# First version of a whole two-layer graph network in raw Bass: a dense count matrix from sorted edges, three GCN convolutions, a top-32 neighbour layer and two layer norms

A Trainium2 kernel in raw Bass, reviewed for correctness before it was run.

## The reference

~~~python
import numpy as np
import jax
import jax.numpy as jnp
def _softmax(x, axis=-1):
    return jax.nn.softmax(x, axis=axis)
def _gelu(x):
    return jax.nn.gelu(x, approximate=True)
def _silu(x):
    return jax.nn.silu(x)
def _sigmoid(x):
    return jax.nn.sigmoid(x)
def _layernorm(x, axis=-1, eps=1e-05):
    m = jnp.mean(x, axis=axis, keepdims=True)
    v = jnp.var(x, axis=axis, keepdims=True)
    return (x - m) / jnp.sqrt(v + eps)
def _scatter_add(tgt, idx, src, axis=0):
    return tgt.at[idx].add(src)
def _segment_sum(src, seg, n):
    return jax.ops.segment_sum(src, seg, n)
kernel_name = 'mk_gnn_resnorm_d2_gnn_r32_5ad928'
def setup_inputs(seed: int=0):
    np.random.seed(seed)
    _w = jnp.asarray
    def _rec_inputs():
        import jax
        import jax.numpy as jnp
        _gk = jax.random.key(seed)
        x = -0.0002117 + 1 * jax.random.normal(jax.random.fold_in(_gk, 1), (3125, 256), jnp.float32)
        src = jax.random.randint(jax.random.fold_in(_gk, 2), (50000,), 0, 3125, jnp.int32)
        dst = jnp.minimum((3125 * jax.random.uniform(jax.random.fold_in(_gk, 3), (50000,)) ** 2.0).astype(jnp.int32), 99999)
        _o = jnp.argsort(dst, stable=True)
        src = src[_o]
        dst = dst[_o]
        return (x, src, dst)
    x, src, dst = _rec_inputs()
    def _L0_gnn_setup():
        import jax, jax.numpy as jnp
        import numpy as np
        N_NODES = 3125
        N_EDGES = 50000
        D = 256
        def _gcn_conv(x, src, dst, W, b, n):
            xw = x @ W
            ones = jnp.ones(dst.shape, dtype=xw.dtype)
            deg = jax.ops.segment_sum(ones, dst, num_segments=n) + 1.0
            dinv = jax.lax.rsqrt(deg)
            coef = dinv[src] * dinv[dst]
            msg = xw[src] * coef[:, None]
            agg = jax.ops.segment_sum(msg, dst, num_segments=n)
            self_loop = (dinv * dinv)[:, None] * xw
            return agg + self_loop + b
        key = jax.random.key(seed)
        ks = jax.random.split(key, 8)
        scale = 1.0 / np.sqrt(D)
        x = jax.random.normal(ks[0], (N_NODES, D), dtype=jnp.float32)
        edge_index = jax.random.randint(ks[1], (2, N_EDGES), 0, N_NODES, dtype=jnp.int64)
        W1 = jax.random.normal(ks[2], (D, D), dtype=jnp.float32) * scale
        b1 = jnp.zeros((D,), dtype=jnp.float32)
        W2 = jax.random.normal(ks[3], (D, D), dtype=jnp.float32) * scale
        b2 = jnp.zeros((D,), dtype=jnp.float32)
        W3 = jax.random.normal(ks[4], (D, D), dtype=jnp.float32) * scale
        b3 = jnp.zeros((D,), dtype=jnp.float32)
        return {'x': x, 'edge_index': edge_index, 'W1': W1, 'b1': b1, 'W2': W2, 'b2': b2, 'W3': W3, 'b3': b3}
    _L0_gnn_all = _L0_gnn_setup()
    _L0_gnn_in = {k: v for k, v in _L0_gnn_all.items() if k in ('W1', 'b1', 'W2', 'b2', 'W3', 'b3')}
    del _L0_gnn_all
    def _L1_gnn_setup():
        import jax, jax.numpy as jnp
        import numpy as np
        N = 3125
        E = 50000
        IN_FEATS = 256
        OUT_FEATS = 256
        MAXK = 32
        def _maxk(x, k):
            _, idx = jax.lax.top_k(x, k)
            rows = jnp.arange(x.shape[0])[:, None]
            mask = jnp.zeros_like(x).at[rows, idx].set(1.0)
            return x * mask
        key = jax.random.key(seed)
        k1, k2, k3, k4, k5 = jax.random.split(key, 5)
        feat = jax.random.normal(k1, (N, IN_FEATS), dtype=jnp.float32)
        W_self = jax.random.normal(k2, (IN_FEATS, OUT_FEATS), dtype=jnp.float32) * (1.0 / np.sqrt(IN_FEATS))
        W_neigh = jax.random.normal(k3, (IN_FEATS, OUT_FEATS), dtype=jnp.float32) * (1.0 / np.sqrt(IN_FEATS))
        src = jax.random.randint(k4, (E,), 0, N, dtype=jnp.int64)
        dst = jax.random.randint(k5, (E,), 0, N, dtype=jnp.int64)
        return {'feat': feat, 'W_self': W_self, 'W_neigh': W_neigh, 'src': src, 'dst': dst}
    _L1_gnn_all = _L1_gnn_setup()
    _L1_gnn_in = {k: v for k, v in _L1_gnn_all.items() if k in ('W_self', 'W_neigh')}
    del _L1_gnn_all
    return {'x': x, 'src': src, 'dst': dst, 'L0_gnn_W1': _L0_gnn_in['W1'], 'L0_gnn_b1': _L0_gnn_in['b1'], 'L0_gnn_W2': _L0_gnn_in['W2'], 'L0_gnn_b2': _L0_gnn_in['b2'], 'L0_gnn_W3': _L0_gnn_in['W3'], 'L0_gnn_b3': _L0_gnn_in['b3'], 'L1_gnn_W_self': _L1_gnn_in['W_self'], 'L1_gnn_W_neigh': _L1_gnn_in['W_neigh']}
def reference(x, src, dst, L0_gnn_W1, L0_gnn_b1, L0_gnn_W2, L0_gnn_b2, L0_gnn_W3, L0_gnn_b3, L1_gnn_W_self, L1_gnn_W_neigh):
    import jax
    import jax.numpy as jnp
    def _L0_gnn_ref(x, edge_index, W1, b1, W2, b2, W3, b3):
        import jax, jax.numpy as jnp
        import numpy as np
        N_NODES = 3125
        N_EDGES = 50000
        D = 256
        def _gcn_conv(x, src, dst, W, b, n):
            xw = x @ W
            ones = jnp.ones(dst.shape, dtype=xw.dtype)
            deg = jax.ops.segment_sum(ones, dst, num_segments=n) + 1.0
            dinv = jax.lax.rsqrt(deg)
            coef = dinv[src] * dinv[dst]
            msg = xw[src] * coef[:, None]
            agg = jax.ops.segment_sum(msg, dst, num_segments=n)
            self_loop = (dinv * dinv)[:, None] * xw
            return agg + self_loop + b
        src, dst = (edge_index[0], edge_index[1])
        n = x.shape[0]
        h = jax.nn.relu(_gcn_conv(x, src, dst, W1, b1, n))
        h = jax.nn.relu(_gcn_conv(h, src, dst, W2, b2, n))
        return _gcn_conv(h, src, dst, W3, b3, n)
    def _L1_gnn_ref(feat, W_self, W_neigh, src, dst):
        import jax, jax.numpy as jnp
        import numpy as np
        N = 3125
        E = 50000
        IN_FEATS = 256
        OUT_FEATS = 256
        MAXK = 32
        def _maxk(x, k):
            _, idx = jax.lax.top_k(x, k)
            rows = jnp.arange(x.shape[0])[:, None]
            mask = jnp.zeros_like(x).at[rows, idx].set(1.0)
            return x * mask
        n = feat.shape[0]
        h_self = feat @ W_self
        h_neigh = feat @ W_neigh
        h_sparse = _maxk(h_neigh, MAXK)
        msg = h_sparse[src]
        summed = jax.ops.segment_sum(msg, dst, num_segments=n)
        deg = jax.ops.segment_sum(jnp.ones((src.shape[0],), dtype=feat.dtype), dst, num_segments=n)
        neigh = summed / jnp.maximum(deg, 1.0)[:, None]
        return h_self + neigh
    edge_index = jnp.stack([src, dst])
    x = _layernorm(x + _L0_gnn_ref(x, edge_index, L0_gnn_W1, L0_gnn_b1, L0_gnn_W2, L0_gnn_b2, L0_gnn_W3, L0_gnn_b3), axis=-1)
    x = _layernorm(x + _L1_gnn_ref(x, L1_gnn_W_self, L1_gnn_W_neigh, src, dst), axis=-1)
    return x
_drawn_inputs = setup_inputs
def setup_inputs(seed=0):
    import zlib
    import numpy as np
    out = dict(_drawn_inputs(seed))
    spreads = {'L0_gnn_b1': (0.0, 0.1), 'L0_gnn_b2': (0.0, 0.1), 'L0_gnn_b3': (0.0, 0.1)}
    factors = {'L0_gnn_W1': 2.835}
    for name, (base, spread) in spreads.items():
        noise = np.random.default_rng([zlib.crc32(name.encode()), seed]).standard_normal(out[name].shape)
        drawn = base * np.exp(spread * noise) if base else spread * noise
        out[name] = jnp.asarray(drawn.astype(out[name].dtype))
    for name, factor in factors.items():
        out[name] = (out[name] * factor).astype(out[name].dtype)
    return out
~~~

## The kernel

A first version; none has passed the check yet.

The kernel turns the sorted edge list into a dense matrix `AT` of edge counts by one-hot matmuls over 352 (window, edge group) steps, and adds the identity for self loops. Every aggregation then becomes a matmul of `AT` with node features held as high and low fp16 parts. The first two convolutions run transposed, with bias and ReLU scaled by the square root of the degree. The third convolution and the neighbour mean run row-wise and end in residual plus layer norm, with five engines pipelined over seven chunks of up to four node tiles.

~~~python
import numpy as np
import concourse.bass as bass
from concourse import mybir
from concourse.alu_op_type import AluOpType as ALU
F32 = mybir.dt.float32
F16 = mybir.dt.float16
I32 = mybir.dt.int32
ACT = mybir.ActivationFunctionType
N = 3125
E = 50000
D = 256
TR = 125
NT = N // TR
HB = D // 128
WIN = 20
NW = -(-N // WIN)
AC = NW * WIN
GE = 256
NG = -(-E // GE)
GK = -(-NG // 128)
GL = NG - 128 * (GK - 1)
ELAST = E - GE * (NG - 1)
NS = NW + NG - 1
AHEAD = 3
RING = AHEAD + 1
NSP = NS + RING
UNROLL = 8
assert NS % UNROLL == 0 and E % 128 < 256 and GK == 2
NOWHERE = 40000
ROUND = 1.5 * 2 ** 23
CT = 4
CW = CT * TR
NC = 1 + (NT - 1) // CT
TOPK = 32
GONE = -3.0e38
def chunk(i):
    if isinstance(i, int) and i < 2:
        return (1, CT) if i == 0 else (0, 1)
    return CT * i - (CT - 1), CT
def first_of(i):
    if isinstance(i, int) and i < 2:
        return CT * i
    return CT * i - (CT - 1)
def gnn(nc, x, src, dst, w1, b1, w2, b2, w3, b3, wself, wneigh, out):
    def sb(name, shape, dt):
        return nc.alloc_sbuf_tensor(name, shape, dt).ap()
    def sem(name):
        return nc.alloc_semaphore(name)
    xparts_dram = [nc.dram_tensor(f"xparts{l}", (NT, TR, 2 * D), F16, kind="Internal").ap() for l in range(3)]
    base_dram = nc.dram_tensor("base", (NT, TR, D), F32, kind="Internal").ap()
    AT = sb("AT", [128, NT * AC], F16)
    X = sb("X", [128, NT * 2 * D], F16)
    S = sb("S", [128, 14 * D], F32)
    W = sb("W", [128, HB, 2 * D], F32)
    W3 = sb("W3", [128, HB, D], F32)
    DG = sb("DG", [128, CT * TR], F32)
    B12 = sb("B12", [128, 2, D], F32)
    B3 = sb("B3", [128, D], F32)
    ident = sb("ident", [128, 128], F32)
    ident16 = sb("ident16", [128, TR], F16)
    one16 = sb("one16", [128, 1], F16)
    one32 = sb("one32", [128, 1], F32)
    tabs = sb("tabs", [128, 8, NT], F32)
    deg, dinv, sdeg, rdeg, rneigh = (tabs[0:TR, i, :] for i in range(5))
    mhalf = tabs[0:TR, 5, :]
    phalf = tabs[0:TR, 6, :]
    steps_off = sb("steps_off", [1, NS], I32)
    stats = sb("stats", [128, CT, 6], F32)
    mv = sb("mv", [128, CT, 2], F32)
    rstd = sb("rstd", [128, CT], F32)
    top8 = sb("top8", [128, TOPK // 8, 8], F32)
    ATt = AT.rearrange("p (t c) -> p t c", t=NT)
    Xt = X.rearrange("p (t a d) -> p t a d", t=NT, a=2)
    St = S.rearrange("p (k d) -> p k d", d=D)
    DGt = DG.rearrange("p (j n) -> p j n", j=CT)
    keyhot = X[:, 0:RING * 2 * 500].rearrange("p (r h n) -> p r h n", r=RING, h=2)
    o = RING * 2 * 500
    lohot = X[:, o:o + RING * 2 * 126].rearrange("p (r h n) -> p r h n", r=RING, h=2)
    o += RING * 2 * 126
    counted = X[:, o:o + RING * 500].rearrange("p (r n) -> p r n", r=RING)
    o += RING * 500
    ints = X[:, o:o + 4 * 2 * GE].bitcast(I32).rearrange("p (q k e) -> p q k e", q=2, k=2)
    o += 4 * 2 * GE
    flts = X[:, o:o + 4 * 2 * GE].bitcast(F32).rearrange("p (q k e) -> p q k e", q=2, k=2)
    o += 4 * 2 * GE
    grouphot = X[:, o:o + 2 * NS].rearrange("p (k s) -> p k s", k=2)
    o += 2 * NS
    assert o <= NT * 2 * D
    KEYS = NT * WIN
    hi = X[:, 0:1024].bitcast(F32).rearrange("p (k e) -> p k e", k=2)
    wd = X[:, 1024:2048].bitcast(F32).rearrange("p (k e) -> p k e", k=2)
    q16 = X[:, 2048:2048 + 3 * 2 * GE].rearrange("p (q k e) -> p q k e", q=3, k=2)
    gcol16 = X[:, 3584:3584 + 256].rearrange("p (k m) -> p k m", k=2)
    assert 3840 <= RING * 2 * 500
    o = 0
    steptab = S[:, o:o + 4 * NSP].rearrange("p (q h s) -> p q h s", q=2, h=2)
    o += 4 * NSP
    iota_s = S[:, o:o + NS]
    o += NS
    bstep = S[:, o:o + NS]
    o += NS
    iota_key = S[:, o:o + KEYS // 2].bitcast(F16)
    o += KEYS // 2
    iota_lo = S[:, o:o + 64].bitcast(F16)
    o += 64
    lastd = S[:, o:o + 4].bitcast(I32)
    o += 4
    gend = S[:, o:o + 2]
    o += 2
    gprev = S[:, o:o + 2]
    o += 2
    gidx = S[:, o:o + 2]
    o += 2
    turn_lo = S[:, o:o + 2 * UNROLL].rearrange("p (h u) -> p h u", h=2)
    o += 2 * UNROLL
    tmpk = S[:, o:o + NS]
    o += NS
    assert o <= 14 * D, o
    P = nc.alloc_psum_tensor("P", [128, 8, 512], F32).ap()
    s_edges = sem("edges_loaded")
    s_prev = sem("previous_dst_loaded")
    s_wts = sem("weights_loaded")
    s_pc = sem("pool_constants_ready")
    s_dc = sem("dve_constants_ready")
    s_v = sem("dve_step_done")
    s_p = sem("pool_step_done")
    s_zero = sem("at_zeroed")
    s_sel = sem("edges_selected")
    s_tab = sem("step_tables_ready")
    s_key = sem("keyhot_ready")
    s_lo = sem("lohot_ready")
    s_turn = sem("turn_columns_copied")
    s_cnt = sem("window_counted")
    s_cp = sem("counted_copied")
    s_add = sem("counted_added")
    s_diag = sem("self_loops_added")
    s_drow = sem("degree_row_summed")
    s_dcp = sem("degree_row_copied")
    s_dcol = sem("degree_columns_ready")
    s_degc = sem("degrees_copied")
    s_pow = sem("degree_powers_ready")
    s_rd = sem("degree_tables_ready")
    s_xl = [sem(f"x_loaded{i}") for i in range(2)]
    s_xh = sem("x1_high_ready")
    s_x1 = sem("x1_parts_ready")
    s_aev = sem("chunk_evacuated")
    s_dg = sem("diagonals_ready")
    s_w1 = sem("w1_applied")
    s_h = sem("hidden_ready")
    s_wx = sem("next_operand_multiplied")
    s_ph = sem("high_parts_ready")
    s_pl = sem("low_parts_ready")
    s_st = sem("parts_stored")
    s_st3 = [sem(f"last_parts_stored{i}") for i in range(2)]
    s_used = sem("operand_tiles_used")
    s_re = [sem(f"operand_reloaded{i}") for i in range(NC)]
    s_xr = [sem(f"residual_loaded{i}") for i in range(2)]
    s_xb = sem("residual_and_bias_ready")
    s_mv = sem("mean_and_variance_ready")
    s_rs = sem("rstd_ready")
    s_ln = sem("normalised")
    s_tr = sem("x1_transposed")
    s_tc = sem("x1_transpose_copied")
    s_hh = sem("self_and_neighbour_ready")
    s_hn = sem("neighbour_copied")
    s_bs = sem("base_ready")
    s_bst = [sem(f"base_stored{i}") for i in range(2)]
    s_sp = sem("sparse_ready")
    s_wn = sem("neighbour_weights_loaded")
    s_nd = sem("self_loops_removed")
    s_topk = sem("topk_step_done")
    s_out = [sem(f"out_stored{i}") for i in range(2)]
    def edge_rows(a, k):
        n = 128 if k == 0 else GL - 1
        return a[128 * k * GE:(128 * k + n) * GE].rearrange("(g e) -> g e", e=GE), n
    def parts_rows(l, t0, nt):
        return xparts_dram[l][bass.ds(t0, nt), :, :].rearrange("t p e -> p t e")
    def tile_rows(a, t0, nt):
        return a[bass.ds(t0, nt), :, :].rearrange("t p d -> p t d")
    x_t = x.rearrange("(t p) d -> t p d", p=TR)
    out_t = out.rearrange("(t p) d -> t p d", p=TR)
    parts_out = S[:, 8 * D:12 * D].bitcast(F16).rearrange("p (j a d) -> p j a d", j=CT, a=2)
    aggT = St[:, 0:4, :].rearrange("p k d -> p (k d)")[:, 0:2 * CW].rearrange("p (h n) -> p h n", h=2)
    hT = St[:, 4:8, :].rearrange("p k d -> p (k d)")[:, 0:2 * CW].rearrange("p (h n) -> p h n", h=2)
    NXG = -(-NT // 4)
    def chunks(eng, step):
        for i in range(3):
            step(i, i)
        with eng.Fori(0, (NC - 3) // 2) as turn:
            step(2 * turn + 3, 3)
            step(2 * turn + 4, 4)
    def slot2(k, j):
        return (first_of(k) + j) % 2
    def ring_slots(k, nt):
        return St[0:TR, 4 * (k % 2):4 * (k % 2) + nt, :]
    def ring_tile(k, j):
        return St[0:TR, 4 * (k % 2) + j, :]
    last_parts = [St[0:TR, 8 + r, :].bitcast(F16).rearrange("p (a d) -> p a d", a=2) for r in range(2)]
    neigh_row = St[0:TR, 10, :]
    neigh_left = St[0:TR, 11, :]
    sparse_row = St[0:TR, 12, :]
    x1T = [DG[:, r * 2 * TR:(r + 1) * 2 * TR].rearrange("p (h n) -> p h n", h=2) for r in range(2)]
    def agg_bank(li, h):
        return P[:, 2 * (li % 2) + h, :]
    with nc.Block() as block:
        @block.sync
        def _(sp):
            for q, a in ((0, src), (1, dst)):
                rows, n = edge_rows(a, 0)
                sp.dma_start(ints[0:n, q, 0, :], rows).then_inc(s_edges, 16)
            sp.wait_ge(s_dc, 1)
            for q, a in ((0, src), (1, dst)):
                rows, n = edge_rows(a, 1)
                sp.dma_start(ints[0:n, q, 1, :], rows).then_inc(s_edges, 16)
                sp.dma_start(ints[n:n + 1, q, 1, 0:ELAST],
                             a[GE * (NG - 1):E].rearrange("(g e) -> g e", g=1)).then_inc(s_edges, 16)
            last = dst[0:(NG - 1) * GE].rearrange("(g e) -> g e", e=GE)[:, GE - 1:GE]
            sp.dma_start(lastd[1:128, 0:1], last[0:127, :],
                         allow_slow_non_contiguous=True).then_inc(s_prev, 16)
            sp.dma_start(lastd[0:GL, 1:2], last[127:NG - 1, :],
                         allow_slow_non_contiguous=True).then_inc(s_prev, 16)
            for a, dest in ((w1, W[:, :, 0:D]), (w2, W[:, :, D:2 * D]), (w3, W3[:, :, :])):
                sp.dma_start(dest, a.rearrange("(h p) d -> p h d", p=128)).then_inc(s_wts, 16)
            for a, dest in ((b1, B12[:, 0, :]), (b2, B12[:, 1, :]), (b3, B3[:, :])):
                sp.dma_start(dest, a.rearrange("(o d) -> o d", o=1).broadcast_to([128, D])).then_inc(s_wts, 16)
            sp.wait_ge(s_add, NS)
            for g in range(NXG):
                nt = min(4, NT - 4 * g)
                if g >= 2:
                    sp.wait_ge(s_x1, 4 * (g - 1))
                sp.dma_start(St[0:TR, 4 * (g % 2):4 * (g % 2) + nt, :],
                             tile_rows(x_t, 4 * g, nt)).then_inc(s_xl[g % 2], 16)
            def reload(l):
                for q in range(NC):
                    t0, nt = (0, 1) if q == 0 else (4 * q - 3, CT)
                    i = {0: 1, 1: 0}.get(q, q)
                    if l < 2:
                        sp.wait_ge(s_st, 16 * (NC * l + max(i + 1, 2 if q < 2 else 0)))
                    else:
                        done = first_of(i) + nt
                        sp.wait_ge(s_st3[0], 16 * ((done + 1) // 2))
                        sp.wait_ge(s_st3[1], 16 * (done // 2))
                    sp.wait_ge(s_used, NC * NC * l + NC * (NC - 1) + q + 1)
                    sp.dma_start(Xt[0:TR, t0:t0 + nt, :, :].rearrange("p t a d -> p t (a d)"),
                                 parts_rows(l, t0, nt)).then_inc(s_re[q], 16)
            for l in range(2):
                for i in range(NC):
                    t0, nt = chunk(i)
                    sp.wait_ge(s_ph, NT * l + first_of(i) + nt)
                    sp.wait_ge(s_pl, NT * l + first_of(i) + nt)
                    sp.dma_start(parts_rows(l, t0, nt),
                                 parts_out[0:TR, 0:nt, :, :].rearrange("p j a d -> p j (a d)")).then_inc(s_st, 16)
                    if l == 0 and i == NC - 1:
                        sp.wait_ge(s_wx, NC)
                        for a, dest in ((wself, W[:, :, 0:D]), (wneigh, W[:, :, D:2 * D])):
                            sp.dma_start(dest, a.rearrange("(h p) d -> p h d", p=128)).then_inc(s_wn, 16)
                reload(l)
            def load_ring(i, rows):
                t0, nt = chunk(i)
                sp.dma_start(ring_slots(i, nt), tile_rows(rows, t0, nt)).then_inc(s_xr[i % 2], 16)
            sp.wait_ge(s_wx, 2 * NC)
            load_ring(0, x_t)
            load_ring(1, x_t)
            for i in range(NC):
                t0, nt = chunk(i)
                for j in range(nt):
                    o = first_of(i) + j
                    sp.wait_ge(s_bs, o + 1)
                    sp.dma_start(tile_rows(base_dram, t0 + j, 1), ring_slots(i, nt)[:, j:j + 1, :]
                                 ).then_inc(s_bst[i % 2], 16)
                    sp.wait_ge(s_ph, 2 * NT + o + 1)
                    sp.wait_ge(s_pl, 2 * NT + o + 1)
                    sp.dma_start(parts_rows(2, t0 + j, 1), last_parts[o % 2].rearrange("p a d -> p (a d)")
                                 .unsqueeze(1)).then_inc(s_st3[o % 2], 16)
                if i + 2 < NC:
                    sp.wait_ge(s_bst[i % 2], 16 * sum(chunk(c)[1] for c in range(i % 2, i + 1, 2)))
                    load_ring(i + 2, x_t)
            reload(2)
            for r in range(2):
                sp.wait_ge(s_bst[r], 16 * sum(chunk(c)[1] for c in range(r, NC, 2)))
            load_ring(0, base_dram)
            load_ring(1, base_dram)
            for i in range(NC):
                t0, nt = chunk(i)
                sp.wait_ge(s_ln, NT + first_of(i) + nt)
                sp.dma_start(tile_rows(out_t, t0, nt), ring_slots(i, nt)).then_inc(s_out[i % 2], 16)
                if i + 2 < NC:
                    sp.wait_ge(s_out[i % 2], 16 * (i // 2 + 1))
                    load_ring(i + 2, base_dram)
            for r in range(2):
                sp.wait_ge(s_out[r], 16 * len(range(r, NC, 2)))
        @block.gpsimd
        def _(pool):
            done = [0]
            def link(ins):
                done[0] += 1
                ins.then_inc(s_p, 1)
                pool.wait_ge(s_p, done[0])
            link(pool.memset(ident[:, :], 0.0))
            link(pool.affine_select(out=ident[:, :], in_=ident[:, :], compare_op=ALU.not_equal, fill=1.0,
                                    base=0, pattern=[[-1, 128]], channel_multiplier=1))
            link(pool.iota(iota_s, pattern=[[1, NS]], base=0, channel_multiplier=0,
                           allow_small_or_imprecise_dtypes=True))
            link(pool.iota(gidx, pattern=[[128, 2]], base=0, channel_multiplier=1,
                           allow_small_or_imprecise_dtypes=True))
            link(pool.iota(iota_key, pattern=[[1, KEYS]], base=1, channel_multiplier=0,
                           allow_small_or_imprecise_dtypes=True))
            pool.iota(iota_lo, pattern=[[1, 128]], base=0, channel_multiplier=0,
                      allow_small_or_imprecise_dtypes=True).then_inc(s_pc, 1)
            half = NT * AC // 4
            pool.memset(AT[:, 0:2 * half].bitcast(F32), 0.0).then_inc(s_zero, 1)
            pool.wait_ge(s_tab, 1)
            with pool.Fori(0, NS // UNROLL) as turn:
                s = turn * UNROLL
                pool.wait_ge(s_lo, s)
                pool.nop(nofuse=True)
                pool.tensor_copy(turn_lo, steptab[:, 1, :, bass.ds(s, UNROLL)]).then_inc(s_turn, 1)
                pool.wait_ge(s_turn, turn + 1)
                for u in range(UNROLL):
                    pool.wait_ge(s_key, s + u + 1)
                    pool.nop(nofuse=True)
                    for h in range(2):
                        last = pool.tensor_scalar(lohot[:, u % RING, h, 0:TR], iota_lo[:, 0:TR],
                                                  turn_lo[:, h, u:u + 1], None, ALU.is_equal)
                    last.then_inc(s_lo, 1)
            pool.wait_ge(s_degc, 1)
            link(pool.tensor_tensor(dinv, deg, mhalf, ALU.pow))
            pool.tensor_tensor(sdeg, deg, phalf, ALU.pow).then_inc(s_pow, 1)
            def finish_rstd(k, li, nt):
                pool.wait_ge(s_mv, li + 1)
                pool.nop(nofuse=True)
                pool.tensor_scalar(rstd[0:TR, 0:nt], mv[0:TR, 0:nt, 1], 1e-5, None, ALU.add).then_inc(s_p, 1)
                pool.wait_ge(s_p, done[0] + 1 + li)
                pool.tensor_tensor(rstd[0:TR, 0:nt], rstd[0:TR, 0:nt], mhalf[:, 0:nt], ALU.pow).then_inc(s_rs, 1)
            def layer3(i, k):
                t0, nt = chunk(i)
                if k == 0:
                    pool.wait_ge(s_wts, 16 * 6)
                pool.wait_ge(s_xr[k % 2], 8 * (i + 2 - k % 2))
                pool.tensor_tensor(ring_slots(k, nt), ring_slots(k, nt),
                                   B3[0:TR, :].unsqueeze(1).broadcast_to([TR, nt, D]), ALU.add).then_inc(s_xb, 1)
                finish_rstd(k, i, nt)
                for j in range(nt):
                    o = first_of(i) + j
                    pool.wait_ge(s_ph, 2 * NT + o + 1)
                    pool.tensor_tensor(last_parts[slot2(k, j)][:, 1, :], sparse_row,
                                       last_parts[slot2(k, j)][:, 0, :], ALU.subtract).then_inc(s_pl, 1)
            chunks(pool, layer3)
            def layer4(i, k):
                finish_rstd(k, NC + i, chunk(i)[1])
            chunks(pool, layer4)
        @block.scalar
        def _(act):
            with act.Fori(0, NS // UNROLL) as turn:
                s = turn * UNROLL
                for u in range(UNROLL):
                    act.wait_ge(s_cnt, s + u + 1)
                    act.activation(counted[0:TR, u % RING, :], P[0:TR, u % RING, 0:KEYS], ACT.Copy).then_inc(s_cp, 1)
            for c in range(NXG):
                n = min(CW, N - CW * c)
                act.wait_ge(s_drow, c + 1)
                act.activation(S[0:1, 8 * D + 512 * (c % 2):8 * D + 512 * (c % 2) + n], P[0:1, c % 2, 0:n],
                               ACT.Copy).then_inc(s_dcp, 1)
            act.wait_ge(s_rd, 1)
            for t in range(NT):
                act.wait_ge(s_xl[t // 4 % 2], 16 * (t // 8 + 1))
                act.activation(Xt[0:TR, t, 0, :], St[0:TR, t % 8, :], ACT.Copy,
                               scale=dinv[:, t:t + 1]).then_inc(s_xh, 1)
            def high_parts(i, k, l):
                t0, nt = chunk(i)
                act.wait_ge(s_wx, NC * l + i + 1)
                if l or k:
                    act.wait_ge(s_st, 16 * (NC * l + i))
                for j in range(nt):
                    act.activation(parts_out[0:TR, j, 0, :], P[0:TR, 6 + j // 2, (j % 2) * D:(j % 2 + 1) * D],
                                   ACT.Copy, scale=rdeg[:, bass.ds(t0 + j, 1)]).then_inc(s_ph, 1)
            def layer1(i, k):
                t0, nt = chunk(i)
                act.wait_ge(s_used, NC * (i + 1))
                if k:
                    act.wait_ge(s_w1, i)
                act.activation(aggT[:, :, 0:nt * TR], P[:, 2 * (k % 2):2 * (k % 2) + 2, 0:nt * TR],
                               ACT.Copy).then_inc(s_aev, 1)
                high_parts(i, k, 0)
            chunks(act, layer1)
            chunks(act, lambda i, k: high_parts(i, k, 1))
            def layer3(i, k):
                nt = chunk(i)[1]
                def copy_transposed(j):
                    o = first_of(i) + j
                    act.wait_ge(s_tr, o + 1)
                    act.activation(x1T[slot2(k, j)], P[:, 4, slot2(k, j) * 256:slot2(k, j) * 256 + 2 * TR]
                                   .rearrange("p (h n) -> p h n", h=2), ACT.Copy).then_inc(s_tc, 1)
                copy_transposed(0)
                for j in range(nt):
                    o = first_of(i) + j
                    act.wait_ge(s_hh, o + 1)
                    if k or j:
                        act.wait_ge(s_sp, o)
                    act.activation(neigh_row, P[0:TR, 6 + slot2(k, j), D:2 * D], ACT.Copy).then_inc(s_hn, 1)
                    if j + 1 < nt:
                        copy_transposed(j + 1)
                    act.wait_ge(s_sp, o + 1)
                    if k >= 3:
                        act.wait_ge(s_st3[slot2(k, j)], 8 * (o - slot2(k, j)))
                    elif o >= 2:
                        act.wait_ge(s_st3[o % 2], 16 * (o // 2))
                    act.activation(last_parts[slot2(k, j)][:, 0, :], sparse_row, ACT.Copy).then_inc(s_ph, 1)
            chunks(act, layer3)
        @block.vector
        def _(dve):
            done = [0]
            def link(ins):
                done[0] += 1
                ins.then_inc(s_v, 1)
                dve.wait_ge(s_v, done[0])
            dve.memset(ints[0:GL, 0, 1, :], 0)
            link(dve.memset(ints[0:GL, 1, 1, :], NOWHERE))
            dve.memset(lastd[0:1, 0:1], 0)
            dve.memset(mhalf, -0.5)
            dve.memset(phalf, 0.5)
            dve.memset(one16[:, :], 1.0)
            dve.memset(one32[:, :], 1.0).then_inc(s_dc, 1)
            quarter = NT * AC // 4
            dve.memset(steptab[:, :, :, NS:NSP], 0.0)
            dve.memset(AT[:, 2 * quarter:4 * quarter].bitcast(F32), 0.0).then_inc(s_zero, 1)
            dve.wait_ge(s_edges, 16 * 6)
            dve.wait_ge(s_prev, 32)
            dve.wait_ge(s_pc, 1)
            srcf, dstf = flts[:, 0, :, :], flts[:, 1, :, :]
            for k, n in ((0, 128), (1, GL)):
                dve.tensor_copy(srcf[0:n, k, :], ints[0:n, 0, k, :])
                link(dve.tensor_copy(dstf[0:n, k, :], ints[0:n, 1, k, :]))
                for a, b, size in ((hi, srcf, TR), (wd, dstf, WIN)):
                    link(dve.tensor_scalar(a[0:n, k, :], b[0:n, k, :], (size - 1) / 2, 1.0 / size,
                                           ALU.subtract, ALU.mult))
                    link(dve.tensor_scalar(a[0:n, k, :], a[0:n, k, :], ROUND, None, ALU.add))
                    link(dve.tensor_scalar(a[0:n, k, :], a[0:n, k, :], ROUND, None, ALU.subtract))
                link(dve.scalar_tensor_tensor(q16[0:n, 1, k, :], hi[0:n, k, :], -float(TR), srcf[0:n, k, :],
                                              ALU.mult, ALU.add))
                link(dve.scalar_tensor_tensor(dstf[0:n, k, :], wd[0:n, k, :], -float(WIN), dstf[0:n, k, :],
                                              ALU.mult, ALU.add))
                link(dve.scalar_tensor_tensor(q16[0:n, 0, k, :], hi[0:n, k, :], float(WIN), dstf[0:n, k, :],
                                              ALU.mult, ALU.add))
                link(dve.tensor_copy(q16[0:n, 2, k, :], wd[0:n, k, :]))
                link(dve.tensor_tensor(gend[0:n, k:k + 1], wd[0:n, k, GE - 1:GE], gidx[0:n, k:k + 1], ALU.add))
                link(dve.tensor_copy(gprev[0:n, k:k + 1], lastd[0:n, k:k + 1]))
                link(dve.tensor_scalar(gprev[0:n, k:k + 1], gprev[0:n, k:k + 1], (WIN - 1) / 2, 1.0 / WIN,
                                       ALU.subtract, ALU.mult))
                link(dve.tensor_scalar(gprev[0:n, k:k + 1], gprev[0:n, k:k + 1], ROUND, None, ALU.add))
                link(dve.tensor_scalar(gprev[0:n, k:k + 1], gprev[0:n, k:k + 1], ROUND, None, ALU.subtract))
                link(dve.scalar_tensor_tensor(gprev[0:n, k:k + 1], gprev[0:n, k:k + 1], -1.0,
                                              gidx[0:n, k:k + 1], ALU.add, ALU.add))
                link(dve.tensor_scalar(tmpk[0:n, :], iota_s[0:n, :], gprev[0:n, k:k + 1], None, ALU.is_gt))
                link(dve.scalar_tensor_tensor(grouphot[0:n, k, :], iota_s[0:n, :], gend[0:n, k:k + 1],
                                              tmpk[0:n, :], ALU.is_le, ALU.mult))
                dve.tensor_scalar(gcol16[0:n, k, :], iota_s[0:n, 0:128], 0.0, gidx[0:n, k:k + 1],
                                  ALU.mult, ALU.add).then_inc(s_v, 1)
                done[0] += 1
            dve.tensor_copy(ident16[:, :], ident[:, 0:TR]).then_inc(s_diag, 1)
            dve.wait_ge(s_sel, 1)
            link(dve.scalar_tensor_tensor(bstep, P[:, 6, 0:NS], -1.0, iota_s, ALU.mult, ALU.add))
            link(dve.tensor_scalar(steps_off[0:1, :], bstep[0:1, :], float(WIN), None, ALU.mult))
            for h in range(2):
                link(dve.tensor_tensor(tmpk, bstep, P[:, 4 + h, 0:NS], ALU.is_equal))
                link(dve.scalar_tensor_tensor(steptab[:, 0, h, 0:NS], P[:, h, 0:NS], 1.0, tmpk,
                                              ALU.add, ALU.mult))
                link(dve.tensor_copy(steptab[:, 1, h, 0:NS], P[:, 2 + h, 0:NS]))
            dve.sem_inc(s_tab, 1)
            def keyhots(s, slot):
                for h in range(2):
                    last = dve.tensor_scalar(keyhot[:, slot, h, :], iota_key,
                                             steptab[:, 0, h, bass.ds(s, 1)], None, ALU.is_equal)
                last.then_inc(s_key, 1)
            for s in range(AHEAD):
                keyhots(s, s)
            dve.wait_ge(s_zero, 2)
            with dve.Fori(0, NS // UNROLL) as turn:
                s = turn * UNROLL
                _, cols = nc.values_load_multi_w_load_instructions(
                    steps_off[0:1, bass.ds(s, UNROLL)], engines=[mybir.EngineType.DVE],
                    min_val=0, max_val=WIN * (NW - 1),
                    skip_runtime_bounds_check_because="windows are numbered 0 to NW - 1")
                for u in range(UNROLL):
                    keyhots(s + u + AHEAD, (u + AHEAD) % RING)
                    dve.wait_ge(s_cp, s + u + 1)
                    dve.wait_ge(s_add, s + u)
                    place = ATt[0:TR, :, bass.ds(cols[u], WIN)]
                    dve.tensor_tensor(place, place, counted[0:TR, u % RING, :]
                                      .rearrange("p (t c) -> p t c", c=WIN), ALU.add).then_inc(s_add, 1)
            def diagonal(op, s_done):
                step = AC + TR
                d = AT[0:TR, 0:(NT - 1) * step].rearrange("p (t c) -> p t c", c=step)[:, :, 0:TR]
                dve.tensor_tensor(d, d, ident16[0:TR, :].unsqueeze(1).broadcast_to([TR, NT - 1, TR]), op)
                d = AT[0:TR, (NT - 1) * step:(NT - 1) * step + TR]
                dve.tensor_tensor(d, d, ident16[0:TR, :], op).then_inc(s_done, 1)
            dve.wait_ge(s_add, NS)
            diagonal(ALU.add, s_diag)
            dve.wait_ge(s_dcol, 1)
            link(dve.tensor_copy(deg, P[0:TR, 2, 0:NT]))
            dve.sem_inc(s_degc, 1)
            link(dve.reciprocal(rdeg, deg))
            link(dve.tensor_scalar(rneigh, deg, -1.0, 1.0, ALU.add, ALU.max))
            link(dve.reciprocal(rneigh, rneigh))
            dve.wait_ge(s_pow, 1)
            dve.sem_inc(s_rd, 1)
            for t in range(NT):
                dve.wait_ge(s_xh, t + 1)
                dve.scalar_tensor_tensor(Xt[0:TR, t, 1, :], St[0:TR, t % 8, :], dinv[:, t:t + 1],
                                         Xt[0:TR, t, 0, :], ALU.mult, ALU.subtract).then_inc(s_x1, 1)
            def diagonals(i):
                t0, nt = chunk(i)
                for j in range(nt):
                    last = dve.tensor_scalar(DGt[0:TR, j, :], ident[0:TR, 0:TR], sdeg[:, bass.ds(t0 + j, 1)],
                                             None, ALU.mult)
                last.then_inc(s_dg, 1)
            def low_parts(i, l):
                t0, nt = chunk(i)
                for j in range(nt):
                    dve.wait_ge(s_ph, NT * l + first_of(i) + j + 1)
                    dve.scalar_tensor_tensor(parts_out[0:TR, j, 1, :],
                                             P[0:TR, 6 + j // 2, (j % 2) * D:(j % 2 + 1) * D],
                                             rdeg[:, bass.ds(t0 + j, 1)], parts_out[0:TR, j, 0, :],
                                             ALU.mult, ALU.subtract).then_inc(s_pl, 1)
            def layer1(i, k):
                nt = chunk(i)[1]
                if k:
                    dve.wait_ge(s_w1, i)
                diagonals(i)
                dve.wait_ge(s_w1, i + 1)
                if k:
                    dve.wait_ge(s_wx, i)
                dve.tensor_scalar(hT[:, :, 0:nt * TR], P[:, 4:6, 0:nt * TR], 0.0, None, ALU.max).then_inc(s_h, 1)
                low_parts(i, 0)
            chunks(dve, layer1)
            def layer2(i, k):
                nt = chunk(i)[1]
                if k:
                    dve.wait_ge(s_used, NC * (NC + i))
                diagonals(i)
                dve.wait_ge(s_used, NC * (NC + i + 1))
                dve.wait_ge(s_wx, NC + i)
                b = 2 * ((NC + k) % 2)
                dve.tensor_scalar(hT[:, :, 0:nt * TR], P[:, b:b + 2, 0:nt * TR], 0.0, None, ALU.max
                                  ).then_inc(s_h, 1)
                low_parts(i, 1)
            chunks(dve, layer2)
            def normalise(i, k, li, bank, scale, count):
                t0, nt = chunk(i)
                base = done[0]
                for j in range(nt):
                    last = dve.scalar_tensor_tensor(ring_tile(k, j),
                                                    P[0:TR, bank + j // 2, (j % 2) * D:(j % 2 + 1) * D],
                                                    scale[:, bass.ds(t0 + j, 1)], ring_tile(k, j),
                                                    ALU.mult, ALU.add)
                last.then_inc(s_aev, 1)
                dve.wait_ge(s_aev, NC + li + 1)
                for j in range(nt):
                    last = dve.bn_stats(stats[0:TR, j, :], ring_tile(k, j))
                last.then_inc(s_v, 1)
                dve.wait_ge(s_v, base + li + 1)
                dve.nop(nofuse=True)
                for j in range(nt):
                    last = dve.bn_aggr(mv[0:TR, j, :], stats[0:TR, j, :])
                last.then_inc(s_mv, 1)
                dve.wait_ge(s_rs, li + 1)
                dve.wait_ge(s_mv, li + 1)
                for j in range(nt):
                    dve.tensor_scalar(ring_tile(k, j), ring_tile(k, j), mv[0:TR, j, 0:1], rstd[0:TR, j:j + 1],
                                      ALU.subtract, ALU.mult).then_inc(s_ln, 1)
            rounds = TOPK // 8
            s_top = s_topk
            def layer3(i, k):
                t0, nt = chunk(i)
                dve.wait_ge(s_used, NC * (2 * NC + i + 1))
                dve.wait_ge(s_xb, i + 1)
                normalise(i, k, i, 2 * ((2 * NC + k) % 2), dinv, 0)
                for j in range(nt):
                    o = first_of(i) + j
                    dve.wait_ge(s_hh, o + 1)
                    dve.tensor_tensor(ring_tile(k, j), ring_tile(k, j), P[0:TR, 6 + slot2(k, j), 0:D], ALU.add
                                      ).then_inc(s_bs, 1)
                    dve.wait_ge(s_hn, o + 1)
                    dve.nop(nofuse=True)
                    n = (2 * rounds) * o
                    row = neigh_row
                    for r in range(rounds):
                        dve.max(top8[0:TR, r, :], row).then_inc(s_top, 1)
                        dve.wait_ge(s_top, n + 2 * r + 1)
                        dve.nop(nofuse=True)
                        dve.match_replace(neigh_left, top8[0:TR, r, :], row, GONE).then_inc(s_top, 1)
                        dve.wait_ge(s_top, n + 2 * r + 2)
                        dve.nop(nofuse=True)
                        row = neigh_left
                    dve.wait_ge(s_pl, 2 * NT + o)
                    dve.scalar_tensor_tensor(sparse_row, neigh_left, GONE, neigh_row, ALU.is_le, ALU.mult
                                             ).then_inc(s_sp, 1)
            chunks(dve, layer3)
            dve.wait_ge(s_used, NC * (3 * NC))
            diagonal(ALU.subtract, s_nd)
            def layer4(i, k):
                dve.wait_ge(s_used, NC * (3 * NC + i + 1))
                dve.wait_ge(s_xr[k % 2], 16 * (4 - k % 2) + 8 * (i + 2 - k % 2))
                normalise(i, k, NC + i, 2 * ((3 * NC + k) % 2), rneigh, NT)
            chunks(dve, layer4)
        @block.tensor
        def _(pe):
            pe.wait_ge(s_diag, 1)
            blocks = ((0, 128), (1, GL))
            for q in range(3):
                for h in range(2):
                    for k, n in blocks:
                        pe.matmul(P[:, 2 * q + h, 0:NS], q16[0:n, q, k, 128 * h:128 * h + 128],
                                  grouphot[0:n, k, :], start=k == 0, stop=k == 1)
            for k, n in blocks:
                last = pe.matmul(P[:, 6, 0:NS], gcol16[0:n, k, :], grouphot[0:n, k, :], start=k == 0, stop=k == 1)
            last.then_inc(s_sel, 1)
            pe.wait_ge(s_tab, 1)
            with pe.Fori(0, NS // UNROLL) as turn:
                s = turn * UNROLL
                for u in range(UNROLL):
                    pe.wait_ge(s_key, s + u + 1)
                    pe.wait_ge(s_lo, s + u + 1)
                    for h in range(2):
                        last = pe.matmul(P[0:TR, u % RING, 0:KEYS], lohot[:, u % RING, h, 0:TR],
                                         keyhot[:, u % RING, h, :], start=h == 0, stop=h == 1)
                    last.then_inc(s_cnt, 1)
            pe.wait_ge(s_diag, 2)
            for c in range(NXG):
                n = min(CW, N - CW * c)
                if c >= 2:
                    pe.wait_ge(s_dcp, c - 1)
                for t in range(NT):
                    last = pe.matmul(P[0:1, c % 2, 0:n], one16[0:TR, :], ATt[0:TR, t, CW * c:CW * c + n],
                                     start=t == 0, stop=t == NT - 1)
                last.then_inc(s_drow, 1)
                pe.wait_ge(s_dcp, c + 1)
                for j in range(n // TR):
                    col = 8 * D + 512 * (c % 2) + j * TR
                    last = pe.matmul(P[0:TR, 2, CT * c + j:CT * c + j + 1], S[0:1, col:col + TR],
                                     one32[0:1, 0:1], start=True, stop=True)
            last.then_inc(s_dcol, 1)
            def agg_group(k, l, t0, nt, tile, n, first, final):
                for u in range(n):
                    t = tile + u
                    if l < 2:
                        rhs = AT[0:TR, bass.ds(t * AC + t0 * TR, nt * TR)]
                        for h in range(2):
                            for a in range(2):
                                lhs = X[0:TR, bass.ds(t * 2 * D + a * D + h * 128, 128)]
                                last = pe.matmul(P[:, 2 * (k % 2) + h, 0:nt * TR], lhs, rhs,
                                                 start=first and u == 0 and a == 0,
                                                 stop=final and u == n - 1 and a == 1)
                    else:
                        for j in range(nt):
                            lhs = AT[0:TR, bass.ds(t * AC + (t0 + j) * TR, TR)]
                            for a in range(2):
                                rhs = X[0:TR, bass.ds(t * 2 * D + a * D, D)]
                                last = pe.matmul(P[0:TR, 2 * (k % 2) + j // 2, (j % 2) * D:(j % 2 + 1) * D],
                                                 lhs, rhs, start=first and u == 0 and a == 0,
                                                 stop=final and u == n - 1 and a == 1)
                return last
            def aggregate(i, k, l, between):
                t0, nt = chunk(i)
                kk = NC * l + k
                for q in range(NC):
                    if k == 0 and l == 0:
                        pe.wait_ge(s_x1, 4 * q + 1)
                    elif k == 0:
                        pe.wait_ge(s_re[q], 16 * l)
                    last = agg_group(kk, l, t0, nt, 0 if q == 0 else 4 * q - 3, 1 if q == 0 else CT,
                                     q == 0, q == NC - 1)
                    last.then_inc(s_used, 1)
                    between(q)
            def diag_bias(bank, l, nt):
                for h in range(2):
                    for j in range(nt):
                        pe.matmul(P[:, bank + h, j * TR:(j + 1) * TR], B12[0:TR, l, 128 * h:128 * h + 128],
                                  DGt[0:TR, j, :], start=False, stop=False)
            def apply_w1(i):
                t0, nt = chunk(i)
                pe.wait_ge(s_aev, i + 1)
                pe.wait_ge(s_dg, i + 1)
                for kt in range(2):
                    for h in range(2):
                        last = pe.matmul(P[:, 4 + h, 0:nt * TR], W[:, kt, 128 * h:128 * h + 128],
                                         aggT[:, kt, 0:nt * TR], start=kt == 0, stop=kt == 1)
                    if kt == 0:
                        diag_bias(4, 0, nt)
                last.then_inc(s_w1, 1)
            def next_operand(i, l):
                nt = chunk(i)[1]
                pe.wait_ge(s_h, NC * l + i + 1)
                if not (isinstance(i, int) and i == 0 and l == 0):
                    pe.wait_ge(s_pl, NT * l + first_of(i))
                for j in range(nt):
                    for kt in range(2):
                        w = W[:, kt, D:2 * D] if l == 0 else W3[:, kt, :]
                        last = pe.matmul(P[0:TR, 6 + j // 2, (j % 2) * D:(j % 2 + 1) * D],
                                         hT[:, kt, j * TR:(j + 1) * TR], w, start=kt == 0, stop=kt == 1)
                last.then_inc(s_wx, 1)
            pe.wait_ge(s_wts, 16 * 6)
            def layer1(i, k):
                def between(q):
                    if k and q == 2:
                        apply_w1(i - 1)
                    if k and q == 5:
                        next_operand(i - 1, 0)
                if k >= 2:
                    pe.wait_ge(s_aev, i - 1)
                aggregate(i, k, 0, between)
            chunks(pe, layer1)
            apply_w1(NC - 1)
            next_operand(NC - 1, 0)
            def layer2(i, k):
                def between(q):
                    if k and q == 3:
                        next_operand(i - 1, 1)
                    if q == 5:
                        pe.wait_ge(s_dg, NC + i + 1)
                        diag_bias(2 * ((NC + k) % 2), 1, chunk(i)[1])
                pe.wait_ge(*((s_aev, 6 + i) if k < 2 else (s_h, NC + i - 1)))
                aggregate(i, k, 1, between)
            chunks(pe, layer2)
            next_operand(NC - 1, 1)
            def transpose_x1(i, k, j):
                o = first_of(i) + j
                pe.wait_ge(s_ln, o + 1)
                if k or j >= 2:
                    pe.wait_ge(s_tc, o - 1)
                for h in range(2):
                    last = pe.transpose(P[:, 4, slot2(k, j) * 256 + h * TR:slot2(k, j) * 256 + (h + 1) * TR],
                                        ring_tile(k, j)[:, 128 * h:128 * h + 128], ident[0:TR, 0:TR])
                last.then_inc(s_tr, 1)
            def self_and_neighbour(i, k, j):
                o = first_of(i) + j
                pe.wait_ge(s_tc, o + 1)
                if k or j >= 2:
                    pe.wait_ge(s_bs, o - 1)
                    pe.wait_ge(s_hn, o - 1)
                for h in range(2):
                    last = pe.matmul(P[0:TR, 6 + slot2(k, j), :], x1T[slot2(k, j)][:, h, :], W[:, h, :],
                                     start=h == 0, stop=h == 1)
                last.then_inc(s_hh, 1)
            def tile_work(i, k, q):
                nt = chunk(i)[1]
                if 1 <= q <= nt:
                    transpose_x1(i, k, q - 1)
                if 2 <= q <= nt + 1:
                    self_and_neighbour(i, k, q - 2)
            def layer3(i, k):
                pe.wait_ge(*((s_h, 2 * NC - 1 + i) if k < 2 else (s_aev, NC + i - 1)))
                prev = {1: 0, 2: 1, 3: 2, 4: 3}
                aggregate(i, k, 2, (lambda q: tile_work(i - 1, prev[k], q)) if k else (lambda q: None))
            pe.wait_ge(s_wn, 32)
            chunks(pe, layer3)
            for q in range(1, CT + 2):
                tile_work(NC - 1, 4, q)
            pe.wait_ge(s_nd, 1)
            def layer4(i, k):
                pe.wait_ge(s_aev, 2 * NC + i - 1)
                aggregate(i, k, 3, lambda q: None)
            chunks(pe, layer4)
def kernel(x, src, dst, L0_gnn_W1, L0_gnn_b1, L0_gnn_W2, L0_gnn_b2, L0_gnn_W3, L0_gnn_b3, L1_gnn_W_self,
           L1_gnn_W_neigh):
    import concourse.bacc as bacc
    from concourse.bass_utils import run_bass_kernel_spmd as run
    nc = bacc.Bacc("TRN2", target_bir_lowering=False, num_devices=1)
    arrays, args = {}, []
    given = [("x", x), ("src", src), ("dst", dst), ("w1", L0_gnn_W1), ("b1", L0_gnn_b1), ("w2", L0_gnn_W2),
             ("b2", L0_gnn_b2), ("w3", L0_gnn_W3), ("b3", L0_gnn_b3), ("wself", L1_gnn_W_self),
             ("wneigh", L1_gnn_W_neigh)]
    for name, a in given:
        a = np.ascontiguousarray(a)
        arrays[f"in_{name}"] = a
        args.append(nc.dram_tensor(f"in_{name}", a.shape, mybir.dt.from_np(a.dtype), kind="ExternalInput").ap())
    args.append(nc.dram_tensor("out", (N, D), F32, kind="ExternalOutput").ap())
    gnn(nc, *args)
    r = run(nc, [arrays], core_ids=[0])
    return r.results[0]["out"]
~~~

## The check

The check is the build for the chip, then a run in the instruction-level simulator with its race detector on. The run must end, and the outputs must be finite and agree with the reference within bounds. The ways it can end:

A. it passes
B. a data race: two accesses to the same memory (SBUF, PSUM or DRAM) that nothing orders, a PSUM bank conflict among them
C. a semaphore race: a wait that different increments can meet, or an increment or clear that is not ordered with a wait and can change what the wait sees
D. deadlock or hang: instructions wait on each other for ever, whether the build finds the cycle, the simulator stops, or the run times out
E. NaN or inf turns up in an output or on the way
F. wrong values: finite, but they differ from the reference by more than the check allows
G. a read of memory that was never written or still holds another tile's data, or an access out of bounds
H. the build refuses the kernel: no space, an operand or instruction that the hardware rules do not allow, or a check of the builder such as low-precision accumulation
I. the chip stops the program with an error

## The review, before the run

Constants: NT=25, NW=157, NG=196, GL=68, NS=352 (44 turns of 8), NC=7, AC=3140.

**Space.** `AT` takes 157000 B and `X` 25600 B per partition. All tensors together come to about 211.4 KB against about 212,800 usable, so it fits. The overlays end at 11808 of 12800 in `X` and 2820 of 3584 in `S`.

**Step tables.** Rounding `(v-(size-1)/2)/size` gives an exact floor. Group g covers steps `gprev < s <= gend`, and the window is s-g, at most 156. Padding edges carry window 2000, which is exact in fp16 and never matches. `lastd` is fully written.

**Count loop.** `keyhots(s+3)` reuses the slot of step s-1 after `s_cp >= s`. Lohot, counted and PSUM slots follow from the same chain, since key s implies that copy s-4 is done and, coming later on VectorE than add s-4, that this add is done too. Extra key columns up to 354 lie in the zeroed tail below 356. Overlapping windows are ordered by `dve.wait_ge(s_add, s + u)`. Safe.

**Degrees and x parts.** Ring waits `4 * (g - 1)` and `16 * (t // 8 + 1)` match their increments.

**Layers 1 and 2.**
- The bank pair is (7l+i)%2. The waits `i - 1`, `6 + i` and `NC + i - 1` each cover the reader two aggregates back.
- `DG` is guarded by `s_w1` and `s_used`, `hT` by `s_wx`, and `parts_out` by `s_st`. Only one store on `s_st` is in flight at a time.
- `reload` waits for the last use of each operand group. No cycle of waits was found.
- `diag_bias` adds with `start=False` inside an open group of the same columns, so it is sound.
- `next_operand` finishes j=0 before j=1 starts, so it is sound.

**Layers 3 and 4, semaphores.** `s_xr`, `s_st3`, `s_bst`, `s_topk` (8 per tile), `s_aev` (7+li+1) and `s_ln` (25+25) all balance. Static k and dynamic i keep the same parity. `x1T`, `neigh_row` and `sparse_row` are each released before rewriting.

**Layers 3 and 4, accumulation. This place deserves the least trust.** For `l >= 2`, `agg_group` writes `P[0:TR, 2 * (k % 2) + j // 2, (j % 2) * D:...]`, so j=0 and j=1 share one bank, as do j=2 and j=3. Both halves use `start=first and u == 0 and a == 0`, and both groups stay open over all 25 source tiles.

The PSUM page of the Trainium skill says a starting matmul clears the written bits of the whole 2 KiB bank on the quadrants it touches, and leaves the data. The order at q=0 is:
1. j=0 starts, then adds its low part.
2. j=1 starts, which clears the bits of j=0's columns.
3. At q=1, j=0 arrives without start, finds clear bits and overwrites.

Source tile 0 is therefore lost for j=0 and j=2. After that overwrite the bits are set and the remaining tiles add properly.

Chunk 0 covers tiles 1 to 4 and later chunks begin at 4i-3, so every odd tile from 1 to 23 is hit: 1500 nodes. Chunk 1 has one tile and escapes.

Nodes 0 to 124 send about 4% of the 50000 edges. Roughly 840 of those should end in odd tiles. A node in tile 23 has about 8 edges, so losing one shifts its neighbour mean by an eighth of a message. The loss occurs in the third convolution and again in the neighbour mean, and the first one also disturbs top-32 choices. Everything stays finite and no semaphore notices.

**Doubtful: bank sharing.** The transpose of tile o+1 writes one half of bank 4 while ScalarE may still copy tile o from the other half. ScalarE and VectorE also read the same bank 6 or 7 concurrently in the high/low split and after `s_hh`. The bytes are disjoint, so an address-based detector stays quiet. A bank-based one would report it before any comparison.

**Numerics otherwise.** High and low fp16 parts keep about 22 bits, counts are exact, and `GONE` is finite and compares equal to itself.

Chances: A 0.06, B 0.17, C 0.02, D 0.02, E 0.01, F 0.62, G 0.02, H 0.07, I 0.01

Forecast: F

## The result

The version failed with a data race.

~~~text
PsumBankConflict: PSUM bank conflict (core 0): DVE READ(P) and the earlier Activation READ(P) both use PSUM bank 6, partitions 0-31, and nothing orders them: the earlier instruction is Activation instruction #387 and engine DVE is only synchronized with Activation instructions through #386. Two engines may not access one 2048-byte PSUM bank within the same 32-partition quadrant at the same time, reads included and whether or not their bytes overlap (here partitions 0-124 on Activation and 0-124 on DVE): the bank is one single-ported RAM per partition and the hardware does not arbitrate. On trn2 the NEFF runs to completion and NRT reports TRAINIUM_NC_ERROR_TYPE_PSUM_COLLISION (NRT_EXEC_COMPLETED_WITH_ERR, code 1004), a colliding read can return corrupted data and a colliding Activation or DVE write is mostly dropped; measured for every pairing of a PE write, an Activation read or write and a DVE read or write in one block, clean across quadrants and across banks. Order the two with a semaphore wait, or put them on different banks. (neuron-cc's scheduler fences such pairs, in a pass concourse does not run; Tile serializes the accesses to each PSUM bank.)
Prior Instruction I-722 : ACT Activation out=[dt.float16@S_set+4608:[[7168, 125], [1, 256]]] in=[dt.float32@P_set+3328:[[4096, 125], [1, 256]], 0, dt.float32@tabs_set+77:[[200, 125], [1, 1]], 0] func=ActivationFunctionType.Copy  update:S[high_parts_ready]++1
Current Instruction I-1512 : DVE TensorScalarPtr wait:S[high_parts_ready]>=1 out=[dt.float16@S_set+4352:[[7168, 125], [1, 256]]] in=[dt.float32@P_set+3072:[[4096, 125], [1, 256]], dt.float32@tabs_set+76:[[200, 125], [1, 1]], dt.float16@S_set+4096:[[7168, 125], [1, 256]]] op0=AluOpType.mult reverse0=False op1=AluOpType.subtract reverse1=False apply_transpose=False is_tensor_scalar_addr=False is_scalar_tensor_tensor=True is_tensor_tensor_scan=False negate_second_output=False  update:S[low_parts_ready]++1
~~~

## The repair

A later version passed the same check. Against the failing version:

~~~diff
--- before.py
+++ after.py
@@ -58,6 +58,7 @@
     B3 = sb("B3", [128, D], F32)
     ident = sb("ident", [128, 128], F32)
     ident16 = sb("ident16", [128, TR], F16)
+    zero16 = sb("zero16", [128, TR], F16)
     one16 = sb("one16", [128, 1], F16)
     one32 = sb("one32", [128, 1], F32)
     tabs = sb("tabs", [128, 8, NT], F32)
@@ -389,12 +390,12 @@
                 def copy_transposed(j):
                     o = first_of(i) + j
                     act.wait_ge(s_tr, o + 1)
-                    act.activation(x1T[slot2(k, j)], P[:, 4, slot2(k, j) * 256:slot2(k, j) * 256 + 2 * TR]
+                    act.activation(x1T[slot2(k, j)], P[:, 4 + slot2(k, j), 0:2 * TR]
                                    .rearrange("p (h n) -> p h n", h=2), ACT.Copy).then_inc(s_tc, 1)
                 copy_transposed(0)
                 for j in range(nt):
                     o = first_of(i) + j
-                    act.wait_ge(s_hh, o + 1)
+                    act.wait_ge(s_bs, o + 1)
                     if k or j:
                         act.wait_ge(s_sp, o)
                     act.activation(neigh_row, P[0:TR, 6 + slot2(k, j), D:2 * D], ACT.Copy).then_inc(s_hn, 1)
@@ -419,6 +420,7 @@
             dve.memset(lastd[0:1, 0:1], 0)
             dve.memset(mhalf, -0.5)
             dve.memset(phalf, 0.5)
+            dve.memset(zero16[:, :], 0.0)
             dve.memset(one16[:, :], 1.0)
             dve.memset(one32[:, :], 1.0).then_inc(s_dc, 1)
             quarter = NT * AC // 4
@@ -517,7 +519,8 @@
             def low_parts(i, l):
                 t0, nt = chunk(i)
                 for j in range(nt):
-                    dve.wait_ge(s_ph, NT * l + first_of(i) + j + 1)
+                    if j % 2 == 0:
+                        dve.wait_ge(s_ph, NT * l + first_of(i) + min(j + 2, nt))
                     dve.scalar_tensor_tensor(parts_out[0:TR, j, 1, :],
                                              P[0:TR, 6 + j // 2, (j % 2) * D:(j % 2 + 1) * D],
                                              rdeg[:, bass.ds(t0 + j, 1)], parts_out[0:TR, j, 0, :],
@@ -641,6 +644,11 @@
                                      one32[0:1, 0:1], start=True, stop=True)
             last.then_inc(s_dcol, 1)
             def agg_group(k, l, t0, nt, tile, n, first, final):
+                if first and l >= 2:
+                    for j in range(0, nt, 2):
+                        w = min(2, nt - j) * D
+                        pe.matmul(P[0:TR, 2 * (k % 2) + j // 2, 0:w], zero16[0:TR, :], AT[0:TR, 0:w],
+                                  start=True, stop=False)
                 for u in range(n):
                     t = tile + u
                     if l < 2:
@@ -657,8 +665,9 @@
                             for a in range(2):
                                 rhs = X[0:TR, bass.ds(t * 2 * D + a * D, D)]
                                 last = pe.matmul(P[0:TR, 2 * (k % 2) + j // 2, (j % 2) * D:(j % 2 + 1) * D],
-                                                 lhs, rhs, start=first and u == 0 and a == 0,
-                                                 stop=final and u == n - 1 and a == 1)
+                                                 lhs, rhs, start=False,
+                                                 stop=final and u == n - 1 and a == 1
+                                                 and (j % 2 == 1 or j == nt - 1))
                 return last
             def aggregate(i, k, l, between):
                 t0, nt = chunk(i)
@@ -729,7 +738,7 @@
                 if k or j >= 2:
                     pe.wait_ge(s_tc, o - 1)
                 for h in range(2):
-                    last = pe.transpose(P[:, 4, slot2(k, j) * 256 + h * TR:slot2(k, j) * 256 + (h + 1) * TR],
+                    last = pe.transpose(P[:, 4 + slot2(k, j), h * TR:(h + 1) * TR],
                                         ring_tile(k, j)[:, 128 * h:128 * h + 128], ident[0:TR, 0:TR])
                 last.then_inc(s_tr, 1)
             def self_and_neighbour(i, k, j):
~~~

## Which parts matter

Each of these was run through the same check:

- only the part of the repair at lines 61 to 61 (from `one16 = sb("one16", [128, 1], F16)`) of the failing version: failed with a data race, as before
- only the part of the repair at lines 392 to 392 (from `act.activation(x1T[slot2(k, j)], P[:, 4, slot2(k, j) * 256:slot2(k, j)`) of the failing version: failed with a data race, as before
- only the part of the repair at lines 660 to 732 (from `lhs, rhs, start=first and u == 0 and a == 0,`) of the failing version: failed with a data race, as before
- the repair without its part at lines 392 to 392 (from `act.activation(x1T[slot2(k, j)], P[:, 4, slot2(k, j) * 256:slot2(k, j)`) of the failing version: failed with a data race ("PsumBankConflict: PSUM bank conflict (core 0): Activation READ(P) and the earlier PE WRITE(P) both use PSUM bank 4, partitions 0-31, and nothing orders them: the earlier instruction is PE instruction #2783 and engine Activation is only synchronized with PE instructions through #2773. Two engines may not access one 2048-byte PSUM bank within the same 32-partition quadrant at the same time, reads included and whether or not their bytes overlap (here partitions 0-127 on PE and 0-127 on Activation): the bank is one single-ported RAM per partition and the har")
- the repair without its part at lines 397 to 422 (from `act.wait_ge(s_hh, o + 1)`) of the failing version: read memory that it had not written, or went out of bounds ("RuntimeError: Attempt to read data for sbuf tensor zero16 (id: 16) accessed memory that's uninitialized")
- the repair without its part at lines 520 to 520 (from `dve.wait_ge(s_ph, NT * l + first_of(i) + j + 1)`) of the failing version: failed with a data race, as before

## Why

The fault is a shared PSUM bank between ScalarE and VectorE in the high/low split after each `next_operand`. The result tile for slot j lies at `P[0:TR, 6 + j // 2, (j % 2) * D:(j % 2 + 1) * D]`, so j=0 and j=1 are the two halves of bank 6, and j=2 and j=3 the two halves of bank 7.

`high_parts` on ScalarE reads the slots of a chunk (four, or one in chunk 1) one after another and increments `s_ph` after each. `low_parts` on VectorE waits per slot:

`dve.wait_ge(s_ph, NT * l + first_of(i) + j + 1)`

The printed instructions place the report exactly.
- VectorE reads `P_set+3072`, which is 6 × 512: bank 6, j=0. It waits for `high_parts_ready` >= 1, so l=0 and this is chunk 0.
- ScalarE reads `P_set+3328`, 256 columns further: bank 6, j=1.
- The scale columns agree. `rdeg` starts at 3 × 25 = 75, and the columns 76 and 77 are tiles 1 and 2, the first two of `chunk(0)`.

The instruction numbers agree too. Before this point ScalarE has issued 352 window copies, 7 degree-row copies and 25 x parts, 384 in all. The `aggT` copy is 385, j=0 is 386 and j=1 is 387. VectorE has seen 386 and no more, and nothing holds 387 back.

So the wait protects the bytes VectorE needs but not the bank. As soon as j=0 is copied, VectorE may read the left half of bank 6 while ScalarE reads the right half.

The repair replaces the wait with one for each pair:

`dve.wait_ge(s_ph, NT * l + first_of(i) + min(j + 2, nt))`

ScalarE has then finished both halves of a bank before VectorE opens it, and moves on to bank 7. In the next chunk ScalarE waits for `s_wx`. The matmuls behind `s_wx` wait for `s_pl` over all earlier tiles, so VectorE is out of both banks. By the code this orders the two engines' reads of banks 6 and 7 in layers 1 and 2. The repair without this part fails with a data race as before, so this repair needs it. It was not run alone.

Two other changes concern the same kind of fault.
- `copy_transposed` and `transpose_x1` move to one bank per slot, `4 + slot2(k, j)`. In the failing version, of ScalarE's copies the transpose of tile o+1 waits for that of tile o-1 and not for that of tile o, so within a chunk it can write bank 4 while ScalarE copies tile o from it. The repair without the ScalarE side fails with an Activation read against a PE write on bank 4. That run is a mixture, since PE already wrote to two banks there, so it does not test the original layout by itself.
- `act.wait_ge(s_bs, o + 1)` in place of `s_hh` puts the read of columns `D:2 * D` after VectorE's read of `0:D` in the same bank. By the code this removes another conflict. The run without its part also lost the `zero16` memset and stopped on the uninitialised read, so it says nothing about this wait.

The remaining changes have nothing to do with the message: `zero16`, the opening matmul in `agg_group`, and `start=False` with the narrowed `stop`. They open each bank once, so that a second `start` no longer clears the first half's written bits. Alone, the `zero16` allocation fails as before, and so does the part at lines 660 to 732, which holds `start=False` and also the PE side of the transpose move. The repair without the accumulation change was not run, so whether that fault would have failed the comparison is not settled.

## On a chip

It can also do harm on a chip. The PSUM page of the Trainium skill reports that a ScalarE read and a VectorE read that meet on one bank and quadrant at the same time, even at disjoint columns, raise `PSUM_COLLISION` with status 1004, and that colliding reads mostly return wrong data. No run shown tells whether the two reads here overlap in time on hardware, though VectorE is released at the moment ScalarE goes on to the next half of the bank.

## The review in hindsight

The review named the cause: "ScalarE and VectorE also read the same bank 6 or 7 concurrently in the high/low split and after `s_hh`." It also named the bank 4 overlap. It then gave B 0.17 and forecast F.

The sentence "The bytes are disjoint, so an address-based detector stays quiet." holds as a conditional. What went wrong is that the review left open which kind of detector runs and weighed B low, although outcome B of the check names "a PSUM bank conflict among them". The PSUM page gives the hazard by bank and quadrant, reads against reads included, and its rule is to guard PSUM by bank, not by address. The next sentence, "A bank-based one would report it before any comparison", was the right conclusion and was left as an aside.

The layers 1 and 2 list shows the same gap. It clears `parts_out` through `s_st` but never sets the two readers of banks 6 and 7 against `j // 2`. Putting slot j beside `first_of(i) + j + 1` would have confirmed that the wait for j=0 leaves ScalarE's read of j=1 free.

The argument about two open groups in one bank follows from the code and the written-bits rule, and the repair changes exactly those lines. But it concerns layers 3 and 4, and the run stopped in chunk 0 of layer 1. Whether it would have failed the comparison was not run.

## What to carry to other kernels

When two engines share a PSUM bank, write down bank and quadrant for each access and look for a wait between every pair, two reads of disjoint columns included. A per-tile semaphore that orders the data is not enough when two tiles are packed into one bank: wait until the first engine has left the bank, or give each tile in flight a bank of its own and still look for a wait between any two engines that touch that bank, as with the two reads after `s_hh`. When the layout moves to separate banks, move writer and reader together. For two accumulation groups open at once in the same bank and quadrants, a `start` on the second clears the first group's written bits, so check for a second `start` there while the first group is still adding.
